# A change to a kernel

A Trainium2 kernel in raw Bass. Each change is traced through the code before it is run; then its result is given, and at the end why.

## The inputs

From the reference program:

~~~python
kernel_name = 'mk_decoder_preln_d2_seqx_r4_5f9f77'
~~~

The reference program's inputs, by name, type and shape:

~~~text
x: float32 [8, 112, 512]
ctx_2048: float32 [8, 375, 512]
mask_BxS2_ik0: int32 [8, 375]
mask_BxS2_bk0: bool [8, 375]
L0_attn_wq: float32 [512, 512]
L0_attn_bq: float32 [512]
L0_attn_wk: float32 [512, 512]
L0_attn_bk: float32 [512]
L0_attn_wv: float32 [512, 512]
L0_attn_bv: float32 [512]
L0_attn_wo: float32 [512, 512]
L0_attn_bo: float32 [512]
L0_xattn_Wq: float32 [512, 512]
L0_xattn_bq: float32 [512]
L0_xattn_Wk: float32 [512, 512]
L0_xattn_bk: float32 [512]
L0_xattn_Wv: float32 [512, 512]
L0_xattn_bv: float32 [512]
L0_xattn_Wo: float32 [512, 512]
L0_xattn_bo: float32 [512]
L0_xattn_ln_gamma: float32 [512]
L0_xattn_ln_beta: float32 [512]
L0_xattn_residual_scale: float32 []
L0_ffn_ln1_w: float32 [512]
L0_ffn_ln2_w: float32 [512]
L0_ffn_Wq: float32 [512, 4096]
L0_ffn_Wk: float32 [512, 512]
L0_ffn_Wv: float32 [512, 512]
L0_ffn_Wo: float32 [4096, 512]
L0_ffn_Wr: float32 [512, 32]
L0_ffn_expert_bias: float32 [32]
L0_ffn_Wg: float32 [32, 512, 256]
L0_ffn_Wu: float32 [32, 512, 256]
L0_ffn_Wd: float32 [32, 256, 512]
L0_ffn_Wsg: float32 [512, 256]
L0_ffn_Wsu: float32 [512, 256]
L0_ffn_Wsd: float32 [256, 512]
L1_attn_Wq: float32 [512, 512]
L1_attn_Wk: float32 [512, 512]
L1_attn_Wv: float32 [512, 512]
L1_attn_Wo: float32 [512, 512]
L1_attn_learnable_bias: float32 [32, 256]
L1_attn_softmax_offset: float32 [32]
L1_xattn_norm_w: float32 [512]
L1_xattn_wq: float32 [512, 512]
L1_xattn_wk: float32 [512, 512]
L1_xattn_wv: float32 [512, 512]
L1_xattn_wo: float32 [512, 512]
L1_xattn_wg: float32 [512, 512]
L1_ffn_w_gate: float32 [2048, 512]
L1_ffn_w_up: float32 [2048, 512]
L1_ffn_w_down: float32 [512, 2048]
~~~

## The kernel

This version passes the check below. Parts that the changes do not touch are left out, as marked.

~~~python
from collections import namedtuple
from contextlib import ExitStack, contextmanager
import numpy as np
import concourse.bass as bass
from concourse import mybir
F32 = mybir.dt.float32
F32R = mybir.dt.float32r
BF16 = mybir.dt.bfloat16
I32 = mybir.dt.int32
U8 = mybir.dt.uint8
ALU = mybir.AluOpType
ACT = mybir.ActivationFunctionType
AX_X = mybir.AxisListType.X
P = 128
B, S, D = 8, 112, 512
KC = D // P
T = B * S
NH = 2
HB = B // NH
HT = T // NH
S2 = 375
CK = 3
CW = S2 // CK
# ... lines 24 to 26 left out
E_MOE, TOPK, EI = 32, 8, 256
# ... lines 28 to 33 left out
HR = D + E_MOE
EW = 2 * KC * EI + NC * D
FFN = 2048
NG = 4
GQ = 8
# ... lines 39 to 48 left out
for _name, _w in (("count", P), ("before", S), ("steps", 2 * E_MOE), ("blocks", T // P), ("token", B), ("spare", 1)):
    MCONSTS[_name] = (_at, _w)
    _at += _w
NMCONST = _at
ROWS = {}
_at = 0
for _name, _w in (("a_bv", D), ("a_bo", D), ("x_bv", D), ("x_bo", D), ("gamma", D), ("beta", D),
                  ("ln1_w", D), ("ln2_w", D), ("norm_w", D), ("expert_bias", E_MOE),
                  ("offset", 32), ("res_scale", 1)):
# ... lines 58 to 63 stand in the diff
    def sem(n):
        taken.append(nc.alloc_semaphore(f"{name}_{n}"))
        return taken[-1]
    yield sem
    nc.clear_and_free_semaphores(taken)
    nc.all_engine_barrier()
class Early:
# ... lines 71 to 73 left out
    def add(self, src, raw, hi, lo):
        for pieces, piece in ((self.srcs, src), (self.raws, raw), (self.his, hi), (self.los, lo)):
            pieces.append(piece)
    def load(self, sp, loaded):
        for src, raw in zip(self.srcs, self.raws):
            sp.dma_start(raw, src).then_inc(loaded, 16)
    def split_high(self, act, loaded, hi_done):
        act.wait_ge(loaded, 16 * len(self.raws))
        for raw, hi in zip(self.raws, self.his):
            act.activation(hi, raw, ACT.Copy).then_inc(hi_done, 1)
    def split_low(self, pool, hi_done, lo_done):
        for n, (raw, hi, lo) in enumerate(zip(self.raws, self.his, self.los)):
            pool.wait_ge(hi_done, n + 1)
            pool.tensor_tensor(lo, raw, hi.bitcast(F32), ALU.subtract).then_inc(lo_done, 1)
def normalise(nc, g, name, src, kind, eps2=0.0, w=None, keep=None, early=None,
              first=False, ahead=()):
    with ExitStack() as ctx:
        def sb(n, shape):
            return ctx.enter_context(nc.sbuf_tensor(f"{name}_{n}", shape, F32))
        sem = ctx.enter_context(semaphores(nc, name))
# ... lines 94 to 96 left out
        stats = g.stats
# ... lines 98 to 103 left out
        stats_done, aggr_done, var_done, rstd_done, h_done = map(sem, ("stats", "aggr", "var", "rstd", "h"))
        ssq_done, ms_done, rrms_done, y_done = map(sem, ("ssq", "ms", "rrms", "y"))
        tr_done, hi_done, lo_done = map(sem, ("tr", "hi", "lo"))
        ready = h_done if kind == "ln" else y_done
        if early:
            early_in, early_hi, early_lo = map(sem, ("early_in", "early_hi", "early_lo"))
        block = ctx.enter_context(nc.Block())
        if early:
            @block.sync
            def _(sp):
                early.load(sp, early_in)
                for dst, src, arrived in ahead:
                    sp.dma_start(dst, src).then_inc(arrived, 16)
        @block.vector
        def _(dve):
            if kind != "rms":
                for b in range(B):
                    if first:
                        dve.bn_stats(stats[:, b, :], src[:, b, :]).then_inc(stats_done, 1)
                for b in range(B):
                    if first:
                        dve.wait_ge(stats_done, b + 1)
                    dve.bn_aggr(mv[:, b, :], stats[:, b, :]).then_inc(aggr_done, 1)
# ... lines 127 to 129 left out
                if kind == "ln_rms":
                    dve.tensor_tensor(ssq[:, :], rstd[:, :], rstd[:, :], ALU.mult).then_inc(ssq_done, 1)
# ... lines 132 to 189 left out
def mm3(pe, out, w_hi, w_lo, x_hi, x_lo, first, last):
    pe.matmul(out, w_hi, x_hi, start=first, stop=False)
    pe.matmul(out, w_hi, x_lo, start=False, stop=False)
    return pe.matmul(out, w_lo, x_hi, start=False, stop=last)
def project(nc, g, name, w_dram, M, out, weights, bias=None, scale=None, rope=None, value=None, also=None,
            early=None, meanwhile=None):
    with ExitStack() as ctx:
        def sb(n, shape, dt=F32):
            return ctx.enter_context(nc.sbuf_tensor(f"{name}_{n}", shape, dt))
        sem = ctx.enter_context(semaphores(nc, name))
        raw, w_hi, w_lo = weights
# ... lines 201 to 205 left out
            early_in, early_hi, early_lo = map(sem, ("early_in", "early_hi", "early_lo"))
        raw_in = [sem("raw_in0"), sem("raw_in1")]
# ... lines 208 to 210 left out
            turned = sb("turned", [P, 4, HT])
            cosd = sb("cosd", [P, 4, HT])
            swap_done, sin_done, cos_done = map(sem, ("swap", "sin", "cos"))
# ... lines 214 to 220 left out
        block = ctx.enter_context(nc.Block())
# ... lines 222 to 225 left out
        def tokens(ap):
            return ap.rearrange("p (b s) -> p b s", b=HB)
        def table(ap):
            return ap.unsqueeze(1).broadcast_to([P, HB, S])
# ... lines 230 to 255 left out
            def split_high(i, u):
                act.wait_ge(raw_in[u], 16 * i)
                act.activation(w_hi[:, u, :], raw[:, u, :], ACT.Copy).then_inc(hi_done, 1)
# ... lines 259 to 296 left out
            def split_low(i, u):
                pool.wait_ge(hi_done, 2 * i + u + 1)
                pool.tensor_tensor(w_lo[:, u, :], raw[:, u, :], w_hi[:, u, :].bitcast(F32),
                                   ALU.subtract).then_inc(lo_done, 1)
# ... lines 301 to 390 left out
def self_attention(nc, g, name, x, qT, kT, v, heads, scale, bias, wo_dram, tables_dram, wo_bias=None, sink=None, bias_in=None,
                   halves=None):
    SG = heads // 16
    N = B * SG
# ... lines 395 to 397 left out
        def sb(n, shape, dt=F32):
            return ctx.enter_context(nc.sbuf_tensor(f"{name}_{n}", shape, dt))
        sem = ctx.enter_context(semaphores(nc, name))
        wo = sb("wo", [P, KC, D])
        s_rows = sb("s_rows", [S, 2, 4, 4, NK])
        p_rows = sb("p_rows", [S, 2, 4, 4, NK])
        top = sb("top", [S, 2, 4, 4])
        pT = sb("pT", [NK, 4, 4, S])
# ... lines 406 to 413 left out
        ps_s, ps_t, ps_o, ps_y = g.bank[0:4], g.bank[4:6], g.bank[6], g.bank[7]
# ... lines 415 to 419 left out
        block = ctx.enter_context(nc.Block())
# ... lines 421 to 427 left out
        def _(sp):
            sp.dma_start(wo[:, :, :], wo_dram).then_inc(wo_in, 16)
            sp.dma_start(tables[:, :], tables_dram).then_inc(tables_in, 16)
# ... lines 431 to 450 left out
            def take_q(b):
                if b >= 2:
                    act.wait_ge(s_done, SG * (b - 1))
                for i in range(2):
                    act.activation(q_half[:, b % 2, i], qT[:, :, b * S:(b + 1) * S], ACT.Copy,
                                   scale=halves[:, i:i + 1]).then_inc(q_done, 1)
            def exponent(n, j):
                act.wait_ge(sub_done, 4 * n + j + 1)
                act.activation(p_rows[:, n % 2, j], p_rows[:, n % 2, j], ACT.Exp).then_inc(exp_done, 1)
# ... lines 460 to 509 left out
            def add(b):
                dve.wait_ge(y_done, b + 1)
                if wo_bias is not None:
                    dve.wait_ge(bo_done, b + 1)
                dve.tensor_tensor(x[:, b, :], ps_y[0:S, :], x[:, b, :], ALU.add).then_inc(add_done, 1)
# ... lines 515 to 582 left out
            def out_rows(b):
                pe.wait_ge(oT_done, b + 1)
                for k in range(KC):
                    y = pe.matmul(ps_y[0:S, :], oT[:, k, :], wo[:, k, :], start=(k == 0), stop=(k == KC - 1))
                y.then_inc(y_done, 1)
# ... lines 588 to 604 left out
def cross_attention(nc, g, name, x, qT, ctx_dram, context, w_hi, w_lo, wo_dram, kind, k_bias=None, v_bias=None,
# ... lines 606 to 609 left out
    with ExitStack() as ctx:
        def sb(n, shape, dt=F32):
            return ctx.enter_context(nc.sbuf_tensor(f"{name}_{n}", shape, dt))
        sem = ctx.enter_context(semaphores(nc, name))
# ... lines 614 to 616 left out
        kT = sb("kT", [P, 2, KC, S2P])
        v = sb("v", [CW, 2, CK, D])
        pT = sb("pT", [CW, 2, 4, CK, S])
# ... lines 620 to 627 left out
            stats = sb("stats", [S, 6])
# ... lines 629 to 635 left out
            p_rows = sb("p_rows", [S, 4, S2])
            n_top = sb("n_top", [S, H])
            den = sb("den", [S, 2, H])
            r_den = sb("r_den", [S, H])
# ... lines 640 to 643 left out
        ps_s, ps_kv, ps_o, ps_y = g.bank[0:4], g.bank[4:6], g.bank[6], g.bank[7]
        block = ctx.enter_context(nc.Block())
# ... lines 646 to 648 left out
        def _(sp):
            sp.dma_start(wo[:, :, :], wo_dram).then_inc(wo_in, 16)
            for b in range(1, B):
                if b > 1:
                    sp.wait_ge(c_lo_done, b - 1)
                sp.dma_start(c_raw[:, :, :], ctx_dram[b]).then_inc(c_in, 16)
        @block.gpsimd
        def _(pool):
            def split_low(b):
                pool.wait_ge(c_hi_done, b)
                pool.tensor_tensor(c_lo[b % 2][:, :, :], c_raw[:, :, :], c_hi[b % 2][:, :, :].bitcast(F32),
                                   ALU.subtract).then_inc(c_lo_done, 1)
# ... lines 661 to 680 left out
            def split_high(b):
                act.wait_ge(c_in, 16 * b)
                if b >= 2:
                    act.wait_ge(kv_mm, UN * (b - 1))
                act.activation(c_hi[b % 2][:, :, :], c_raw[:, :, :], ACT.Copy).then_inc(c_hi_done, 1)
# ... lines 686 to 856 left out
        def _(pe):
# ... lines 858 to 904 left out
            def turn(b, h):
                pe.wait_ge(exp_done, H * b + h + 1)
                for kc in range(CK):
                    t = pe.transpose(ps_s[h % 4][0:CW, kc * S:(kc + 1) * S], p_rows[:, h % 4, kc * CW:(kc + 1) * CW],
                                     g.const("ident")[0:S, 0:S])
                t.then_inc(t_done, 1)
            def values(b, c):
# ... lines 912 to 931 left out
                o.then_inc(pv_done, 1)
# ... lines 933 to 940 left out
            def out_rows(b):
                pe.wait_ge(oT_done, b + 1)
                for k in range(KC):
                    y = pe.matmul(ps_y[0:S, :], oT[:, k, :], wo[:, k, :], start=(k == 0), stop=(k == KC - 1))
                y.then_inc(y_done, 1)
# ... lines 946 to 960 left out
            def max_batch(b):
                for c in range(KC):
                    at = (0, 8, 12, 20)[c]
# ... lines 964 to 978 left out
                    project_part(b + 1, at + 2, at + 4)
                    if c + 1 < KC:
                        scores(b, c + 1)
                    values(b, c)
            project_part(0, 0, UN * KC)
            pe.wait_ge(wo_in, 16)
            if not clip:
                pe.wait_ge(one_set, 1)
            for b in range(B):
                if clip:
                    clip_batch(b)
                else:
                    max_batch(b)
# ... lines 992 to 1006 stand in the diff
        den = sb("den", [S, 2, 4])
# ... lines 1008 to 1164 stand in the diff
            return ctx.enter_context(nc.sbuf_tensor(f"{name}_{n}", shape, dt))
        sem = ctx.enter_context(semaphores(nc, name))
        mc = sb("consts", [P, NMCONST])
        y = sb("y", [S, B, D])
        hT = sb("hT", [P, KC, T])
        wr = sb("wr", [P, KC, E_MOE])
        shared = sb("shared", [P, EW])
# ... lines 1172 to 1175 left out
        scT = sb("scT", [E_MOE, T])
# ... lines 1177 to 1184 left out
        before = sb("before", [S, S], BF16)
# ... lines 1186 to 1190 left out
        first = sb("first", [S, E_MOE])
# ... lines 1192 to 1194 left out
        row = sb("row", [S, B, TOPK])
# ... lines 1196 to 1203 left out
        rows = sb("slot_rows", [P, 3, HR])
# ... lines 1205 to 1211 left out
        ps_gu, ps_a, ps_d, ps_t = g.bank[0:2], g.bank[2], g.bank[3:5], g.bank[5:7]
# ... lines 1213 to 1220 left out
        (consts_in, wr_in, shared_in, ring_in, rows_set, tail_set, share_set, sums_set) = map(sem, (
# ... lines 1222 to 1225 left out
        (zero_set, c16_done, aggr_done, sq_done, ms_done, rrms_done, y_done, tr_done, hT_done, x_done) = map(sem, (
            "zero", "c16", "aggr", "sq", "ms", "rrms", "y", "tr", "hT", "x"))
        (sc_done, scT_done, sct_done, sig_done, step, pos_done, nb_step, start_done, key_step, etab_mm, etab_done,
         or_done, list_done, idx_done) = map(sem, (
             "sc", "scT", "sct", "sig", "step", "pos", "nb_step", "start", "key_step", "etab_mm", "etab", "or",
             "list", "idx"))
        (gu_done, silu_done, prod_done, at_done, aT_done, dn_done, add_done) = map(sem, (
            "gu", "silu", "prod", "at", "aT", "dn", "add"))
        (bt_done, bT_done, yb_done) = map(sem, ("bt", "bT", "yb"))
        block = ctx.enter_context(nc.Block())
# ... lines 1236 to 1442 left out
            dve.tensor_copy(before[:, :], mconst("before")[0:S]).then_inc(c16_done, 1)
# ... lines 1444 to 1626 left out
        sem = ctx.enter_context(semaphores(nc, name))
# ... lines 1628 to 1630 left out
        block = ctx.enter_context(nc.Block())
# ... lines 1632 to 1634 left out
        def _(sp):
            for h in range(B // 2):
                sp.dma_start(x[:, 2 * h:2 * h + 2, :], pair(sums_dram[0], h)).then_inc(x_in[h], 16)
        @block.scalar
        def _(act):
            for h in range(B // 2):
                act.dma_start(t[:, 2 * h:2 * h + 2, :], pair(sums_dram[1], h)).then_inc(t_in[h], 16)
# ... lines 1642 to 1650 left out
def experts(nc, g, name, w_dram, E, acc, weights, shares_dram=None):
    U = NH * NC
    DT = NH * KC
    with ExitStack() as ctx:
        def sb(n, shape, dt=F32):
            return ctx.enter_context(nc.sbuf_tensor(f"{name}_{n}", shape, dt))
        sem = ctx.enter_context(semaphores(nc, name))
        raw, w_hi, w_lo = weights
# ... lines 1659 to 1665 left out
         zero) = map(sem, ("raw_in", "hi", "lo", "gu", "silu", "prod", "sh", "ah", "al", "d", "acc", "zero"))
        share_in = [sem("share_in0"), sem("share_in1")]
        block = ctx.enter_context(nc.Block())
# ... lines 1669 to 1693 left out
            def split_low(e, slot, i):
                pool.wait_ge(hi_done, NP_ * e + i + 1)
                pool.tensor_tensor(w_lo[:, slot, i * PW:(i + 1) * PW], raw[:, i * PW:(i + 1) * PW],
                                   w_hi[:, slot, i * PW:(i + 1) * PW].bitcast(F32), ALU.subtract).then_inc(lo_done, 1)
# ... lines 1698 to 1714 left out
            def split_high(e, slot, i):
                if i == 0:
                    act.wait_ge(raw_in, 16 * e)
                act.activation(w_hi[:, slot, i * PW:(i + 1) * PW], raw[:, i * PW:(i + 1) * PW], ACT.Copy).then_inc(hi_done, 1)
# ... lines 1719 to 1736 left out
            def add(e, t):
                for f in range(KC):
                    n = DT * e + KC * t + f
                    dve.wait_ge(d_done, n + 1 + D0)
                    dst = acc[:, f, t * HT:(t + 1) * HT]
                    dve.tensor_tensor(dst, ps_d[f][:, 0:HT], dst, ALU.add).then_inc(acc_done, 1)
# ... lines 1743 to 1764 left out
        def _(pe):
# ... lines 1766 to 1794 left out
            pe.sem_inc(d_done, D0)
            each_expert(pe, body)
            down(E - 1, (E - 1) % 2, 1)
def add_back(nc, g, name, x, acc, out=None):
    with semaphores(nc, name) as sem, nc.Block() as block:
        t_done, x_done, stored = map(sem, ("t", "x", "stored"))
        @block.tensor
        def _(pe):
            for b in range(B):
# ... lines 1804 to 1807 left out
                t.then_inc(t_done, 1)
        @block.vector
        def _(dve):
            for b in range(B):
                dve.wait_ge(t_done, b + 1)
                dve.tensor_tensor(x[:, b, :], g.bank[b % 4][0:S, :], x[:, b, :], ALU.add).then_inc(x_done, 1)
# ... lines 1814 to 1816 left out
        if out is not None:
            @block.sync
            def _(sp):
                for i in range(2):
                    sp.wait_ge(x_done, HB * (i + 1))
# ... lines 1822 to 1825 left out
def transposed(nc, g, name):
    with nc.sbuf_tensor(f"{name}_hT_hi", [P, KC, T], F32R) as hi, nc.sbuf_tensor(f"{name}_hT_lo", [P, KC, T], F32R) as lo:
        g.hT_hi, g.hT_lo = hi, lo
        yield
def flat(w):
    return w.rearrange("p i k n -> p (i k n)")
class Shared:
    pass
OutputNorm = namedtuple("OutputNorm", "rs bo_rs gamma beta")
def program(nc, a, out):
    with ExitStack() as ctx:
        def sb(n, shape, dt=F32):
            return ctx.enter_context(nc.sbuf_tensor(n, shape, dt))
# ... lines 1839 to 1849 stand in the diff
        y_valid = sb("y_valid", [CW, B * CK])
# ... lines 1851 to 1857 stand in the diff
        loaded = nc.alloc_semaphore("loaded")
# ... lines 1859 to 1864 stand in the diff
                sp.dma_start(x[:, :, :], a["x"].rearrange("b s d -> s b d")).then_inc(x_in, 16)
                sp.dma_start(consts[:, :], a["consts"]).then_inc(x_in, 16)
                sp.wait_ge(x_in, 32)
            @block.scalar
            def _(act):
                act.dma_start(pvec[:, :], a["pvec"]).then_inc(loaded, 16)
# ... lines 1871 to 1883 stand in the diff
                    dve.wait_ge(ready, 4)
                    dve.tensor_scalar(bo_rs[:, :], g.row("x_bo"), rs[:, 0:1], None, ALU.mult).then_inc(ready, 1)
                    dve.tensor_scalar(x_high[:, :], x_high[:, :], 50.0, None, ALU.subtract).then_inc(ready, 1)
        def weight_pair(st, name):
            return tuple(st.enter_context(nc.sbuf_tensor(f"{name}_{n}", [P, 2, KC * P], dt))
                         for n, dt in (("raw", F32), ("w_hi", F32R), ("w_lo", F32R)))
        def first_pair(w_dram, weights, reuses=False):
            return Early([w_dram[u] for u in range(2)], *([w[:, u, :] for u in range(2)] for w in weights), reuses)
        def context_parts(st, name):
            return tuple(st.enter_context(nc.sbuf_tensor(f"{name}_c_{n}", [P, KC, S2P], dt))
                         for n, dt in (("raw", F32), ("hi", F32R), ("lo", F32R)))
        def expert_weights(st, name):
            return (st.enter_context(nc.sbuf_tensor(f"{name}_raw", [P, EW], F32)),
                    st.enter_context(nc.sbuf_tensor(f"{name}_w_hi", [P, 2, EW], F32R)),
                    st.enter_context(nc.sbuf_tensor(f"{name}_w_lo", [P, 2, EW], F32R)))
        def first_expert(w_dram, weights):
            raw, w_hi, w_lo = weights
# ... lines 1901 to 1903 left out
        with ExitStack() as st:
            qk = st.enter_context(nc.sbuf_tensor("a_qk", [P, 2 * KC, T], F32))
            v = st.enter_context(nc.sbuf_tensor("a_v", [S, B, D], F32))
            with transposed(nc, g, "a"), ExitStack() as w:
                weights = weight_pair(w, "a")
# ... lines 1909 to 1912 left out
            causal = g.const("causal")[0:S].unsqueeze(1).broadcast_to([S, 4, S])
            self_attention(nc, g, "a_att", x, qk[:, 0:KC], qk[:, KC:2 * KC], v, 16, 32 ** -0.5, lambda sg, j: causal,
                           a["a_wo"], a["spread4"], wo_bias=g.row("a_bo")[0:S])
        with ExitStack() as st:
            q = st.enter_context(nc.sbuf_tensor("x_q", [P, KC, T], F32))
            kv_hi = st.enter_context(nc.sbuf_tensor("x_kv_hi", [P, 2, KC, D], F32R))
            kv_lo = st.enter_context(nc.sbuf_tensor("x_kv_lo", [P, 2, KC, D], F32R))
            context = context_parts(st, "x")
            with transposed(nc, g, "x"), ExitStack() as w:
                weights = weight_pair(w, "x")
                kv_raw = w.enter_context(nc.sbuf_tensor("x_kv_raw", [P, 2 * KC * D], F32))
                normalise(nc, g, "x_norm", x, "ln", early=first_pair(a["x_wq"], weights),
                          ahead=[(kv_raw[:, :], a["x_wkv"], x_kv_in),
                                 (context[0][:, :, :], a["ctxT"][0], x_ctx_in)])
                project(nc, g, "x_proj", a["x_wq"], KC, q, weights, bias=pvec[:, 8:12], scale=32 ** -0.5,
                        also=(a["x_wkv"], kv_raw, flat(kv_hi), flat(kv_lo), x_kv_in),
                        early=Early([a["ctxT"][0]], *([c[:, :, :]] for c in context), arrived=x_ctx_in))
            cross_attention(nc, g, "x_att", x, q, a["ctxT"], context, kv_hi, kv_lo, a["x_wo"], "clip", k_bias=pvec[:, 12:16],
# ... lines 1931 to 1936 stand in the diff
                kT = st.enter_context(nc.sbuf_tensor("f_kT", [P, NG, T], F32))
# ... lines 1938 to 1958 stand in the diff
        y_bias = ctx.enter_context(nc.sbuf_tensor("y_bias", [P, B * S2], BF16))
        with ExitStack() as st:
            qk = st.enter_context(nc.sbuf_tensor("b_qk", [P, 2 * KC, T], F32))
            v = st.enter_context(nc.sbuf_tensor("b_v", [S, B, 2 * D], F32))
            bias = st.enter_context(nc.sbuf_tensor("b_bias", [S, 32, S], F32))
            with transposed(nc, g, "b"), ExitStack() as w:
                weights = weight_pair(w, "b")
                y_mask_row = w.enter_context(nc.sbuf_tensor("y_mask_row", [P, B * S2], U8))
                def mask_to_bias(dve):
                    dve.wait_ge(y_mask_in, 16)
                    dve.tensor_scalar(y_bias[:, :], y_mask_row[:, :], 1.0, -NEG, ALU.subtract, ALU.mult)
                normalise(nc, g, "b_norm", x, "ln", early=first_pair(a["b_wqk"], weights),
# ... lines 1971 to 1977 left out
        with ExitStack() as st:
            q = st.enter_context(nc.sbuf_tensor("y_q", [P, KC, T], F32))
            gate = st.enter_context(nc.sbuf_tensor("y_gate", [S, B, D], F32))
            kv_hi = st.enter_context(nc.sbuf_tensor("y_kv_hi", [P, 2, KC, D], F32R))
            kv_lo = st.enter_context(nc.sbuf_tensor("y_kv_lo", [P, 2, KC, D], F32R))
            context = context_parts(st, "y")
            with transposed(nc, g, "y"), ExitStack() as w:
                weights = weight_pair(w, "y")
                kv_raw = w.enter_context(nc.sbuf_tensor("y_kv_raw", [P, 2 * KC * D], F32))
                normalise(nc, g, "y_norm", x, "ln_rms", eps2=1e-6, w=g.row("norm_w")[0:S], keep=gate,
                          early=first_pair(a["y_wq"], weights),
                          ahead=[(kv_raw[:, :], a["y_wkv"], y_kv_in),
                                 (context[0][:, :, :], a["ctxT"][0], y_ctx_in)])
                project(nc, g, "y_proj", a["y_wq"], KC, q, weights, scale=32 ** -0.5,
                        value=(a["y_wg"], gate, None, None, None), also=(a["y_wkv"], kv_raw, flat(kv_hi), flat(kv_lo), y_kv_in),
                        early=Early([a["ctxT"][0]], *([c[:, :, :]] for c in context), arrived=y_ctx_in))
            cross_attention(nc, g, "y_att", x, q, a["ctxT"], context, kv_hi, kv_lo, a["y_wo"], "max", mask_cols=y_valid,
                            mask_row=y_bias, gate=gate)
        with ExitStack() as st:
            acc = st.enter_context(nc.sbuf_tensor("z_acc", [P, KC, T], F32))
            with transposed(nc, g, "z"), ExitStack() as w:
                weights = expert_weights(w, "z")
# ... lines 2000 to 2029 left out
        at = np.arange(P) % half
# ... lines 2031 to 2034 left out
    for heads in (4, 8):
# ... lines 2036 to 2047 left out
    at = np.arange(P)
# ... lines 2049 to 2087 left out
    for n, keys, values in (("x_wkv", "L0_xattn_Wk", "L0_xattn_Wv"), ("y_wkv", "L1_xattn_wk", "L1_xattn_wv")):
# ... lines 2089 to 2106 left out
~~~

## The check

Each version is built for the chip and then run in the instruction-level simulator with its race detector on. The run must end, and the outputs must be finite and agree with the reference within bounds. A version can fail by a data race, a semaphore race, a deadlock, NaN or inf, wrong values, a read of memory that it has not written, or a refusal by the build. The simulator fills memory that was never written with NaN and refuses most reads of bytes that still belong to an earlier tile.

## Change 1, to the kernel above

~~~diff
--- before.py
+++ after.py
@@ -58,6 +58,7 @@
     ROWS[_name] = (_at, _w)
     _at += _w
 NROW = _at
+NROW0 = 6 * D
 @contextmanager
 def semaphores(nc, name):
     taken = []
@@ -992,15 +993,22 @@
             if not clip:
                 spread(B - 1)
             out_rows(B - 1)
-def group_attention(nc, g, name, x2, q, kT, v, grp, wo_hi, wo_lo, causal, early=None, row_stats=False):
+def group_attention(nc, g, name, x2, q, kT, v, weights, wq_dram, wo_dram, rope, causal):
+    N = NG * B
+    UG = NH * GQ
+    LEAD = 11
     W = 4 * S
+    PIECE = 2 * D
     scale = float(P) ** -0.5
     with ExitStack() as ctx:
         def sb(n, shape, dt=F32):
             return ctx.enter_context(nc.sbuf_tensor(f"{name}_{n}", shape, dt))
         sem = ctx.enter_context(semaphores(nc, name))
-        q_now = sb("q_now", [P, 2, 4, S])
-        v_now = sb("v_now", [S, P])
+        raw, w_hi, w_lo = weights
+        wo_raw = sb("wo_raw", [P, GQ * D])
+        wo_hi = sb("wo_hi", [P, GQ * D], F32R)
+        wo_lo = sb("wo_lo", [P, GQ * D], F32R)
+        turned = sb("turned", [P, 2, HT])
         p_rows = sb("p_rows", [S, 2, 4, S])
         pT = sb("pT", [S, 2, 4, S])
         top = sb("top", [S, 2, 4])
@@ -1008,157 +1016,308 @@
         r_den = sb("r_den", [S, 2, 4])
         oT_hi = sb("oT_hi", [P, 2, 4, S], F32R)
         oT_lo = sb("oT_lo", [P, 2, 4, S], F32R)
-        ps_s, ps_t, ps_o, ps_y = g.bank[0:2], g.bank[2:4], g.bank[4:6], g.bank[6:8]
-        (q_done, v_done, s_done, sr_done, top_done, sub_done, exp_done, den_done, r_done, pn_done, t_done, pT_done,
-         pv_done, oh_done, ol_done, y_done, add_done) = map(sem, (
-             "q", "v", "s", "sr", "top", "sub", "exp", "den", "r", "pn", "t", "pT", "pv", "oh", "ol", "y", "add"))
-        if early:
-            early_in, early_hi, early_lo = map(sem, ("early_in", "early_hi", "early_lo"))
+        ps_st, ps_q, ps_o, ps_y = g.bank[0:2], g.bank[2:4], g.bank[4:6], g.bank[6:8]
+        raw_in = [sem("raw_in0"), sem("raw_in1")]
+        (wh_done, wl_done, qm_done, swap_done, sin_done, cos_done, q_done) = map(sem, (
+            "wh", "wl", "qm", "swap", "sin", "cos", "q"))
+        (wo_in, wo_free, woh_done, wol_pool, wol_dve) = map(sem, ("wo_in", "wo_free", "woh", "wol_pool", "wol_dve"))
+        (s_done, sr_done, top_done, sub_done, exp_done, den_done, r_done, pn_done, t_done, pT_done, pv_done, oh_done, ol_done,
+         y_done, add_done) = map(sem, (
+             "s", "sr", "top", "sub", "exp", "den", "r", "pn", "t", "pT", "pv", "oh", "ol", "y", "add"))
         block = ctx.enter_context(nc.Block())
         def heads(ap):
             return ap[:, 0:W].rearrange("p (h s) -> p h s", h=4)
-        def each_batch(e, body):
-            body(0, True, 2)
-            with e.Fori(1, B - 2) as b:
-                body(b, False, 2)
-            body(B - 2, False, 1)
-            body(B - 1, False, 0)
-        if early:
-            @block.sync
-            def _(sp):
-                early.load(sp, early_in)
+        def tokens(ap):
+            return ap.rearrange("p (b s) -> p b s", b=HB)
+        def table(ap):
+            return ap.unsqueeze(1).broadcast_to([P, HB, S])
+        def unit_of(i):
+            return i // UG, i // GQ % NH, i % GQ
+        def unit_a(n):
+            return 2 * n + LEAD
+        def unit_b(n):
+            return 2 * n + LEAD + 1
+        def exists(i):
+            return i < NG * UG
+        def piece(p):
+            return slice(p * PIECE, (p + 1) * PIECE)
+        @block.sync
+        def _(sp):
+            def load_wo(grp):
+                if grp:
+                    sp.wait_ge(wol_pool, 2 * grp)
+                    sp.wait_ge(wol_dve, 2 * grp)
+                for p in range(4):
+                    sp.dma_start(wo_raw[:, piece(p)], wo_dram[grp, :, piece(p)]).then_inc(wo_in, 16)
+            for i in range(2, NG * UG):
+                grp, t, m = unit_of(i)
+                if i >= 4:
+                    sp.wait_ge(wl_done, i - 3)
+                sp.dma_start(raw[:, i % 2, :], wq_dram[grp, m]).then_inc(raw_in[i % 2], 16)
+                if i == 3:
+                    load_wo(0)
+                if i % UG == 2 and i > 2 and grp < NG:
+                    load_wo(grp)
         @block.gpsimd
         def _(pool):
+            def split_low(i):
+                if not exists(i):
+                    return
+                pool.wait_ge(wh_done, i - 1)
+                pool.tensor_tensor(w_lo[:, i % 2, :], raw[:, i % 2, :], w_hi[:, i % 2, :].bitcast(F32),
+                                   ALU.subtract).then_inc(wl_done, 1)
+            def sine(i):
+                if not exists(i):
+                    return
+                pool.wait_ge(swap_done, 2 * i + 2)
+                pool.tensor_tensor(tokens(turned[:, i % 2, :]), tokens(turned[:, i % 2, :]), table(rope[1]),
+                                   ALU.mult).then_inc(sin_done, 1)
+            def output_weights(grp):
+                for p in range(2):
+                    pool.wait_ge(woh_done, 4 * grp + p + 1)
+                    pool.tensor_tensor(wo_lo[:, piece(p)], wo_raw[:, piece(p)], wo_hi[:, piece(p)].bitcast(F32),
+                                       ALU.subtract).then_inc(wol_pool, 1)
             def subtract(n, u):
-                pool.wait_ge(top_done, n + 1)
+                pool.wait_ge(top_done, 2 * n + u + 1)
                 pool.tensor_tensor(p_rows[:, u], p_rows[:, u], top[:, u, :].unsqueeze(2).broadcast_to([S, 4, S]),
                                    ALU.subtract).then_inc(sub_done, 1)
             def probabilities(n, u):
-                pool.wait_ge(r_done, n + 1)
+                pool.wait_ge(r_done, 2 * n + u + 1)
                 pool.tensor_tensor(p_rows[:, u], p_rows[:, u], r_den[:, u, :].unsqueeze(2).broadcast_to([S, 4, S]),
                                    ALU.mult).then_inc(pn_done, 1)
-            def softmax(b):
-                for u in range(2):
-                    subtract(2 * b + u, u)
-                for u in range(2):
-                    probabilities(2 * b + u, u)
-            def body(b, first, left):
-                if left:
-                    softmax(b + 1)
-            softmax(0)
-            each_batch(pool, body)
-            if early:
-                early.split_low(pool, early_hi, early_lo)
+            for i in range(LEAD):
+                sine(i)
+                split_low(i + 2)
+                if i == 5:
+                    output_weights(0)
+                if i == GQ:
+                    subtract(0, 0)
+                    subtract(0, 1)
+            probabilities(0, 0)
+            probabilities(0, 1)
+            for n in range(N):
+                if n:
+                    sine(unit_b(n - 1))
+                    split_low(unit_b(n - 1) + 2)
+                sine(unit_a(n))
+                if n + 1 < N:
+                    for u in range(2):
+                        subtract(n + 1, u)
+                    for u in range(2):
+                        probabilities(n + 1, u)
+                split_low(unit_a(n) + 2)
+                if n and n % B == 0:
+                    output_weights(n // B)
         @block.scalar
         def _(act):
-            def take_q(b):
+            def split_high(i):
+                if not exists(i):
+                    return
+                act.wait_ge(raw_in[i % 2], 16 * (i // 2))
+                act.wait_ge(qm_done, i - 1)
+                act.activation(w_hi[:, i % 2, :], raw[:, i % 2, :], ACT.Copy).then_inc(wh_done, 1)
+            def swap(i):
+                if not exists(i):
+                    return
+                act.wait_ge(qm_done, i + 1)
+                if i >= 2:
+                    act.wait_ge(q_done, i - 1)
+                act.activation(turned[0:64, i % 2, :], ps_q[i % 2][64:P, 0:HT], ACT.Copy).then_inc(swap_done, 1)
+                act.activation(turned[64:P, i % 2, :], ps_q[i % 2][0:64, 0:HT], ACT.Copy).then_inc(swap_done, 1)
+            def output_weights(grp):
+                for p in range(4):
+                    act.wait_ge(wo_in, 16 * (4 * grp + 4))
+                    if grp and p < 3:
+                        act.wait_ge(wo_free, 3 * grp - 2 + p)
+                    elif grp:
+                        act.wait_ge(y_done, B * grp)
+                    act.activation(wo_hi[:, piece(p)], wo_raw[:, piece(p)], ACT.Copy).then_inc(woh_done, 1)
+            def exponent(n, u):
+                act.wait_ge(sub_done, 2 * n + u + 1)
+                act.activation(p_rows[:, u], p_rows[:, u], ACT.Exp).then_inc(exp_done, 1)
+            def turned_rows(n, u):
+                act.wait_ge(t_done, 2 * n + u + 1)
+                if n:
+                    act.wait_ge(pv_done, 2 * n - 1 + u)
+                act.activation(pT[:, u], heads(ps_st[u][0:S]), ACT.Copy).then_inc(pT_done, 1)
+            def heads_high(n, u):
+                act.wait_ge(pv_done, 2 * n + u + 1)
+                if n:
+                    act.wait_ge(y_done, n)
+                act.activation(oT_hi[:, u], heads(ps_o[u]), ACT.Copy).then_inc(oh_done, 1)
+            for i in range(LEAD):
+                swap(i)
+                split_high(i + 2)
+                if i == 4:
+                    output_weights(0)
+                if i == GQ + 1:
+                    exponent(0, 0)
+                    exponent(0, 1)
+            for n in range(N):
                 for u in range(2):
-                    act.activation(q_now[:, u], q[:, 4 * u:4 * u + 4, bass.ds(b * S, S)], ACT.Copy).then_inc(q_done, 1)
-            def take_v(b):
-                act.activation(v_now[:, :], v[:, bass.ds(b, 1), grp * P:(grp + 1) * P].squeeze(1), ACT.Copy
-                               ).then_inc(v_done, 1)
-            def exponents(b):
+                    turned_rows(n, u)
+                if n:
+                    swap(unit_b(n - 1))
+                    split_high(unit_b(n - 1) + 2)
+                swap(unit_a(n))
+                split_high(unit_a(n) + 2)
+                if n + 1 < N:
+                    for u in range(2):
+                        exponent(n + 1, u)
+                if n and n % B == 0:
+                    output_weights(n // B)
                 for u in range(2):
-                    act.wait_ge(sub_done, 2 * b + u + 1)
-                    act.activation(p_rows[:, u], p_rows[:, u], ACT.Exp).then_inc(exp_done, 1)
-            def body(b, first, left):
-                for u in range(2):
-                    act.wait_ge(t_done, 2 * b + u + 1)
-                    act.activation(pT[:, u], heads(ps_t[u][0:S]), ACT.Copy).then_inc(pT_done, 1)
-                if left:
-                    exponents(b + 1)
-                if left == 2:
-                    act.wait_ge(s_done, 2 * b + 4)
-                    take_q(b + 2)
-                for u in range(2):
-                    act.wait_ge(pv_done, 2 * b + u + 1)
-                    act.activation(oT_hi[:, u], heads(ps_o[u]), ACT.Copy).then_inc(oh_done, 1)
-                if left:
-                    take_v(b + 1)
-            take_q(0)
-            take_v(0)
-            exponents(0)
-            act.wait_ge(s_done, 2)
-            take_q(1)
-            each_batch(act, body)
-            if early:
-                early.split_high(act, early_in, early_hi)
+                    heads_high(n, u)
         @block.vector
         def _(dve):
-            def scale_mask_max(b):
+            def cosine(i):
+                if not exists(i):
+                    return
+                dve.wait_ge(qm_done, i + 1)
+                grp, t, m = unit_of(i)
+                if grp:
+                    dve.wait_ge(s_done, 2 * (B * (grp - 1) + HB * (t + 1)))
+                dve.tensor_tensor(tokens(q[:, m, t * HT:(t + 1) * HT]), tokens(ps_q[i % 2][:, 0:HT]), table(rope[0]),
+                                  ALU.mult).then_inc(cos_done, 1)
+            def put_q(i):
+                if not exists(i):
+                    return
+                grp, t, m = unit_of(i)
+                now = q[:, m, t * HT:(t + 1) * HT]
+                dve.wait_ge(sin_done, i + 1)
+                dve.wait_ge(cos_done, i + 1)
+                dve.tensor_tensor(now, now, turned[:, i % 2, :], ALU.add).then_inc(q_done, 1)
+            def output_weights(grp):
+                for p in range(2, 4):
+                    dve.wait_ge(woh_done, 4 * grp + p + 1)
+                    dve.tensor_tensor(wo_lo[:, piece(p)], wo_raw[:, piece(p)], wo_hi[:, piece(p)].bitcast(F32),
+                                      ALU.subtract).then_inc(wol_dve, 1)
+            def scale_mask_max(n, u):
+                dve.wait_ge(s_done, 2 * n + u + 1)
+                if n:
+                    dve.wait_ge(t_done, 2 * n - 1 + u)
+                dve.scalar_tensor_tensor(p_rows[:, u], heads(ps_st[u][0:S]), scale, causal, ALU.mult,
+                                         ALU.add).then_inc(sr_done, 1)
+                dve.wait_ge(sr_done, 2 * n + u + 1)
+                dve.tensor_reduce(top[:, u, :], p_rows[:, u], AX_X, ALU.max).then_inc(top_done, 1)
+            def denominator(n, u):
+                dve.wait_ge(exp_done, 2 * n + u + 1)
+                dve.tensor_reduce(den[:, u, :], p_rows[:, u], AX_X, ALU.add).then_inc(den_done, 1)
+                dve.wait_ge(den_done, 2 * n + u + 1)
+                dve.reciprocal(r_den[:, u, :], den[:, u, :]).then_inc(r_done, 1)
+            def add(n):
+                b = n % B
+                dve.wait_ge(y_done, n + 1)
+                if n >= B:
+                    dve.wait_ge(add_done, n - B + 1)
+                dve.tensor_tensor(x2[:, b, :], ps_y[n % 2][0:S, :], x2[:, b, :], ALU.add).then_inc(add_done, 1)
+                if n >= N - B:
+                    dve.wait_ge(add_done, n + 1)
+                    dve.bn_stats(g.stats[:, b, :], x2[:, b, :])
+            def heads_low(n, u):
+                dve.wait_ge(oh_done, 2 * n + u + 1)
+                dve.tensor_tensor(oT_lo[:, u], heads(ps_o[u]), oT_hi[:, u].bitcast(F32),
+                                  ALU.subtract).then_inc(ol_done, 1)
+            for i in range(LEAD):
+                cosine(i)
+                put_q(i)
+                if i == 6:
+                    output_weights(0)
+                if i == GQ:
+                    scale_mask_max(0, 0)
+                    scale_mask_max(0, 1)
+            denominator(0, 0)
+            denominator(0, 1)
+            for n in range(N):
+                if n:
+                    cosine(unit_b(n - 1))
+                    put_q(unit_b(n - 1))
+                cosine(unit_a(n))
+                if n + 1 < N:
+                    for u in range(2):
+                        scale_mask_max(n + 1, u)
+                put_q(unit_a(n))
+                if n + 1 < N:
+                    for u in range(2):
+                        denominator(n + 1, u)
+                if n:
+                    add(n - 1)
+                if n and n % B == 0:
+                    output_weights(n // B)
                 for u in range(2):
-                    dve.wait_ge(s_done, 2 * b + u + 1)
-                    dve.scalar_tensor_tensor(p_rows[:, u], heads(ps_s[u][0:S]), scale, causal, ALU.mult,
-                                             ALU.add).then_inc(sr_done, 1)
-                    dve.wait_ge(sr_done, 2 * b + u + 1)
-                    dve.tensor_reduce(top[:, u, :], p_rows[:, u], AX_X, ALU.max).then_inc(top_done, 1)
-            def denominator(n, u):
-                dve.wait_ge(exp_done, n + 1)
-                dve.tensor_reduce(den[:, u, :], p_rows[:, u], AX_X, ALU.add).then_inc(den_done, 1)
-                dve.wait_ge(den_done, n + 1)
-                dve.reciprocal(r_den[:, u, :], den[:, u, :]).then_inc(r_done, 1)
-            def add(n, b, u):
-                dve.wait_ge(y_done, n + 1)
-                dve.wait_ge(add_done, n + 2)
-                dve.tensor_tensor(x2[:, bass.ds(b, 1), :], ps_y[u][0:S, :].unsqueeze(1), x2[:, bass.ds(b, 1), :],
-                                  ALU.add).then_inc(add_done, 1)
-                if row_stats and u == 1:
-                    dve.wait_ge(add_done, n + 3)
-                    dve.bn_stats(g.stats[:, bass.ds(b, 1), :].squeeze(1), x2[:, bass.ds(b, 1), :].squeeze(1))
-            def body(b, first, left):
-                if left:
-                    scale_mask_max(b + 1)
-                for u in range(2):
-                    if not first:
-                        add(2 * b - 2 + u, b - 1, u)
-                    if left:
-                        denominator(2 * b + 2 + u, u)
-                for u in range(2):
-                    dve.wait_ge(oh_done, 2 * b + u + 1)
-                    dve.tensor_tensor(oT_lo[:, u], heads(ps_o[u]), oT_hi[:, u].bitcast(F32),
-                                      ALU.subtract).then_inc(ol_done, 1)
-            dve.sem_inc(add_done, 2)
-            scale_mask_max(0)
-            for u in range(2):
-                denominator(u, u)
-            each_batch(dve, body)
-            for u in range(2):
-                add(2 * B - 2 + u, B - 1, u)
+                    heads_low(n, u)
+            add(N - 1)
         @block.tensor
         def _(pe):
-            def scores(b):
+            def query(i):
+                if not exists(i):
+                    return
+                grp, t, m = unit_of(i)
+                if i >= 2:
+                    pe.wait_ge(wl_done, i - 1)
+                    pe.wait_ge(swap_done, 2 * i - 2)
+                    pe.wait_ge(cos_done, i - 1)
+                for k in range(KC):
+                    at = slice(k * P, (k + 1) * P)
+                    now = slice(t * HT, (t + 1) * HT)
+                    o = mm3(pe, ps_q[i % 2][:, 0:HT], w_hi[:, i % 2, at], w_lo[:, i % 2, at],
+                            g.hT_hi[:, k, now], g.hT_lo[:, k, now], k == 0, k == KC - 1)
+                o.then_inc(qm_done, 1)
+            def scores(n):
+                grp, b = divmod(n, B)
+                now = slice(b * S, (b + 1) * S)
+                pe.wait_ge(q_done, UG * grp + (GQ if b < HB else UG))
                 for u in range(2):
-                    pe.wait_ge(q_done, 2 * b + u + 1)
+                    if n:
+                        pe.wait_ge(pT_done, 2 * n - 1 + u)
                     for j in range(4):
-                        s = pe.matmul(ps_s[u][0:S, j * S:(j + 1) * S], q_now[:, u, j, :], kT[:, grp, bass.ds(b * S, S)],
+                        s = pe.matmul(ps_st[u][0:S, j * S:(j + 1) * S], q[:, 4 * u + j, now], kT[:, grp, now],
                                       start=True, stop=True)
                     s.then_inc(s_done, 1)
-            def out_rows(b):
+            def turn(n, u):
+                pe.wait_ge(pn_done, 2 * n + u + 1)
+                for j in range(4):
+                    t = pe.transpose(ps_st[u][0:S, j * S:(j + 1) * S], p_rows[:, u, j, :], g.const("ident")[0:S, 0:S])
+                t.then_inc(t_done, 1)
+            def values(n):
+                grp, b = divmod(n, B)
                 for u in range(2):
-                    pe.wait_ge(ol_done, 2 * b + u + 1)
-                    pe.wait_ge(add_done, 2 * b + u + 1)
-                    for j in range(4):
-                        at = slice((4 * u + j) * D, (4 * u + j + 1) * D)
-                        y = mm3(pe, ps_y[u][0:S, :], oT_hi[:, u, j, :], oT_lo[:, u, j, :], wo_hi[:, at], wo_lo[:, at],
-                                j == 0, j == 3)
-                    y.then_inc(y_done, 1)
-            def body(b, first, left):
+                    pe.wait_ge(pT_done, 2 * n + u + 1)
+                    if n:
+                        pe.wait_ge(ol_done, 2 * n - 1 + u)
+                    pe.matmul(ps_o[u][:, 0:W], v[:, b, grp * P:(grp + 1) * P], pT[:, u], start=True, stop=True
+                              ).then_inc(pv_done, 1)
+            def out_rows(n):
+                grp, b = divmod(n, B)
+                if n >= 2:
+                    pe.wait_ge(add_done, n - 1)
+                for h in range(GQ):
+                    if h % 4 == 0:
+                        pe.wait_ge(ol_done, 2 * n + h // 4 + 1)
+                    if b == 0 and h % 2 == 0:
+                        pe.wait_ge(wol_pool if h < 4 else wol_dve, 2 * grp + h // 2 % 2 + 1)
+                    at = slice(h * D, (h + 1) * D)
+                    y = mm3(pe, ps_y[n % 2][0:S, :], oT_hi[:, h // 4, h % 4, :], oT_lo[:, h // 4, h % 4, :],
+                            wo_hi[:, at], wo_lo[:, at], h == 0, h == GQ - 1)
+                    if b == B - 1 and h % 2 and h < GQ - 1:
+                        y.then_inc(wo_free, 1)
+                y.then_inc(y_done, 1)
+            for i in range(GQ + 1):
+                query(i)
+            scores(0)
+            for i in range(GQ + 1, LEAD):
+                query(i)
+            for n in range(N):
                 for u in range(2):
-                    pe.wait_ge(pn_done, 2 * b + u + 1)
-                    for j in range(4):
-                        t = pe.transpose(ps_t[u][0:S, j * S:(j + 1) * S], p_rows[:, u, j, :], g.const("ident")[0:S, 0:S])
-                    t.then_inc(t_done, 1)
-                if left:
-                    scores(b + 1)
-                if not first:
-                    out_rows(b - 1)
-                pe.wait_ge(v_done, b + 1)
-                for u in range(2):
-                    pe.wait_ge(pT_done, 2 * b + u + 1)
-                    pe.matmul(ps_o[u][:, 0:W], v_now[:, :], pT[:, u], start=True, stop=True).then_inc(pv_done, 1)
-            scores(0)
-            each_batch(pe, body)
-            out_rows(B - 1)
+                    turn(n, u)
+                query(unit_a(n))
+                if n + 1 < N:
+                    scores(n + 1)
+                if n:
+                    out_rows(n - 1)
+                values(n)
+                query(unit_b(n))
+            out_rows(N - 1)
 def moe(nc, g, name, x, x2, w, wr_dram, bias, consts_dram, w_dram, rows_dram, sums_dram):
     with ExitStack() as ctx:
         def sb(n, shape, dt=F32):
@@ -1839,11 +1998,14 @@
         g = Shared()
         g.bank = [ctx.enter_context(nc.psum_tensor(f"bank{i}", [P, 512], F32)) for i in range(8)]
         consts = sb("consts", [P, NCONST])
-        rows = sb("slot_rows", [P, NROW])
+        rows = sb("late_rows", [P, NROW - NROW0])
         pvec = sb("pvec", [P, 16])
         x = sb("x", [S, B, D])
         g.const = lambda n: consts[:, CONSTS[n][0]:CONSTS[n][0] + CONSTS[n][1]]
-        g.row = lambda n: rows[:, ROWS[n][0]:ROWS[n][0] + ROWS[n][1]]
+        def row(n):
+            at, width = ROWS[n]
+            return rows0[:, at:at + width] if at < NROW0 else rows[:, at - NROW0:at - NROW0 + width]
+        g.row = row
         x_mask = sb("x_mask", [CW, B * CK], I32)
         x_high = sb("x_high", [CW, B * CK])
         y_mask = sb("y_mask", [CW, B * CK], U8)
@@ -1851,7 +2013,6 @@
         g.ones = sb("ones", [P, 32])
         g.stats = sb("stats", [S, B, 6])
         rs = sb("rs", [P, 1])
-        bo_rs = sb("bo_rs", [P, D])
         m_rows = nc.dram_tensor("m_rows", (TROWS, HR), F32).ap()
         m_sums = [nc.dram_tensor(f"m_sum{i}", (TROWS, D), F32).ap() for i in range(2)]
         x_in = nc.alloc_semaphore("x_in")
@@ -1859,6 +2020,9 @@
         ready = nc.alloc_semaphore("ready")
         x_kv_in, x_ctx_in, y_kv_in, y_ctx_in, b_bias_in, y_mask_in = (
             nc.alloc_semaphore(n) for n in ("x_kv_in", "x_ctx_in", "y_kv_in", "y_ctx_in", "b_bias_in", "y_mask_in"))
+        first_two = ctx.enter_context(ExitStack())
+        rows0 = first_two.enter_context(nc.sbuf_tensor("early_rows", [P, NROW0], F32))
+        bo_rs = first_two.enter_context(nc.sbuf_tensor("bo_rs", [P, D], F32))
         with nc.Block() as block:
             @block.sync
             def _(sp):
@@ -1871,13 +2035,14 @@
                 act.dma_start(x_mask[:, :], a["x_mask"]).then_inc(loaded, 16)
                 act.dma_start(y_mask[:, :], a["y_mask"]).then_inc(loaded, 16)
                 act.wait_ge(x_in, 32)
-                act.dma_start(rows[:, :], a["rows"].partition_broadcast(P)).then_inc(loaded, 16)
+                act.dma_start(rows0[:, :], a["rows"][0:NROW0].partition_broadcast(P)).then_inc(loaded, 16)
+                act.dma_start(rows[:, :], a["rows"][NROW0:NROW].partition_broadcast(P)).then_inc(loaded, 16)
         def small_parts():
             with nc.Block() as block:
                 @block.vector
                 def _(dve):
                     dve.memset(g.ones[:, :], 1.0).then_inc(ready, 1)
-                    dve.wait_ge(loaded, 16 * 4)
+                    dve.wait_ge(loaded, 16 * 5)
                     dve.tensor_scalar(x_high[:, :], x_mask[:, :], 0.5, 100.0, ALU.is_gt, ALU.mult).then_inc(ready, 1)
                     dve.tensor_copy(y_valid[:, :], y_mask[:, :]).then_inc(ready, 1)
                     dve.tensor_scalar(rs[:, :], g.row("res_scale"), 0.0, 0.3, ALU.max, ALU.min).then_inc(ready, 1)
@@ -1931,6 +2096,7 @@
                             v_bias=g.row("x_bv")[0:CW], mask_cols=x_high,
                             norm=OutputNorm(rs=rs[0:S, 0:1], bo_rs=bo_rs[0:S, :], gamma=g.row("gamma")[0:S],
                                             beta=g.row("beta")[0:S]))
+        first_two.close()
         with nc.sbuf_tensor("f_x2", [S, B, D], F32) as x2:
             with ExitStack() as st:
                 v = st.enter_context(nc.sbuf_tensor("f_v", [S, B, D], F32))
@@ -1938,21 +2104,13 @@
                 weights = weight_pair(st, "f")
                 causal = g.const("causal")[0:S].unsqueeze(1).broadcast_to([S, 4, S])
                 rope = (g.const("cos128"), g.const("sin128"), 0)
-                with transposed(nc, g, "f"), ExitStack() as inner:
+                with transposed(nc, g, "f"):
                     normalise(nc, g, "f_norm", x, "ln_rms", eps2=1e-5, w=g.row("ln1_w")[0:S], keep=x2,
                               early=first_pair(a["f_wk"], weights))
                     project(nc, g, "f_k", a["f_wk"], NG, kT, weights, rope=rope, value=(a["f_wv"], v, NG, P, None),
                             early=first_pair(a["f_wq"][0], weights, reuses=True))
-                    q = inner.enter_context(nc.sbuf_tensor("f_q", [P, GQ, T], F32))
-                    wo_hi = inner.enter_context(nc.sbuf_tensor("f_wo_hi", [P, GQ * D], F32R))
-                    wo_lo = inner.enter_context(nc.sbuf_tensor("f_wo_lo", [P, GQ * D], F32R))
-                    for grp in range(NG):
-                        with nc.sbuf_tensor(f"f_wo_raw{grp}", [P, 2 * D], F32) as wo_raw:
-                            project(nc, g, f"f_q{grp}_proj", a["f_wq"][grp], GQ, q, weights, rope=rope,
-                                    also=(a["f_wo"][grp], wo_raw, wo_hi, wo_lo, None))
-                        group_attention(nc, g, f"f_att{grp}", x2, q, kT, v, grp, wo_hi, wo_lo, causal,
-                                        first_pair(a["f_wq"][grp + 1], weights) if grp + 1 < NG else None,
-                                        row_stats=grp + 1 == NG)
+                    with nc.sbuf_tensor("f_q", [P, GQ, T], F32) as q:
+                        group_attention(nc, g, "f_att", x2, q, kT, v, weights, a["f_wq"], a["f_wo"], rope, causal)
             moe(nc, g, "m", x, x2, g.row("ln2_w")[0:S], a["m_wr"], g.row("expert_bias")[0:S], a["m_consts"],
                 a["m_w"], m_rows, m_sums)
         sum_back(nc, g, "m_add", x, m_sums)
~~~

### Trace

1. The hunks in order.
   - `NROW0 = 6 * D`: new constant.
   - `group_attention`: rewritten from per-group to all 32 (group, batch) steps. It adds `raw/w_hi/w_lo`, `wo_raw/wo_hi/wo_lo`, `turned`. Banks: `ps_st` 0-1, `ps_q` 2-3, `ps_o` 4-5, `ps_y` 6-7. About 29 semaphores. All five engine bodies change.
   - `rows` is split into `late_rows` and `early_rows`. `g.row` chooses. `bo_rs` moves into `first_two`, closed after `x_att`. `loaded` goes from 4 to 5 DMAs.
   - The call site drops the per-group projections and allocates `f_q` inside `transposed`.

2. Rows. The first six names (`a_bv` to `beta`) are D wide each, 3072 = `NROW0`, so no row straddles. `loaded` receives pvec, x_mask, y_mask, rows0, rows = 5 × 16, and DVE waits `16 * 5`. Is an early row read after the close? The printed later uses are `ln1_w`, `ln2_w`, `norm_w`, `expert_bias`, all late. `bo_rs` is last read in `x_att`, before the close. Nothing allocated after `first_two` outlives it, so the close is LIFO.

3. Space in the new attention, bytes per partition: late_rows 6404, pvec 64, x, x2, v 49152, kT 14336, weights 12288, hT pair 28672, q 28672, wo three 49152, turned, p_rows and pT 10752, oT pair 7168, small tensors about 96 + 640. Total about 207400, plus `consts`, whose `NCONST` is left out. The Trainium skill gives about 208 KiB usable, 212992. The old `f_q` projection held rows 18692, bo_rs 2048, the same 49152 + 14336 + 12288 + 57344, wo 36864, and, if its rope buffers are the two printed, 14336: near 205900. Growth is about 1.5 KB. Some 5500 bytes remain for consts (room for 1390 columns; ident, causal and rope tables of 112 to 128 columns each are a fraction of that). The exact total cannot be formed, and the printed part fits.

4. Weight ring. SP loads i=2,3 freely, then i≥4 waits `wl_done, i - 3`, the count after `split_low(i-2)`. At i=4 that is 1. `raw_in[i % 2]` reaches 16*(i//2): 16 at i=2, 32 at i=4, 496 at i=62, with one DMA in flight per semaphore. `split_high(i)` waits `qm_done, i - 1`, the end of `query(i-2)`. `query(i)` waits `wl_done, i - 1`. Units 0 and 1 come from the `f_k` early pair. Closed.

5. Issue order of units. Lead covers 0..10, with splits up to 12. For n, ACT splits 2n+12 then 2n+13; n=0 splits only 13. Pool does the same. `query(2n+11)` needs `split_low(2n+11)`, at the end of Pool's trip n-1. `query(2n+12)` needs the one at the head of Pool's trip n (n=0: lead). Counts stay consecutive. Units above 63 are skipped on every engine.

6. Can `scores(n+1)` wait for a unit finished only behind `scale_mask_max(n+1)`? Before it DVE has finished units up to `unit_b(n-1)` = 2n+10, so `q_done` is 2n+11. n+1=8: needs 24, has 25. n+1=12: needs 32, has 33. n+1=28: needs 64 at n=27, has 65 nominal, capped at 64. At the start, `scores(0)` needs 8 and follows `query(8)`; DVE's first max comes after `put_q(8)`. `query(9)` and ACT's `swap(9)` need nothing later than that. No cycle.

7. Overwriting q. `cosine(16)` runs at DVE trip 3 and waits `s_done` ≥ 8, scores 0..3; `scores(3)` was issued at PE trip 2. `cosine(24)` at trip 7 waits 16, scores 0..7, issued by trip 6. `put_q` waits both `sin_done` and `cos_done`.

8. `turned` and `ps_q`. `swap(i)` waits `q_done, i - 1`, i.e. `put_q(i-2)`, the last reader. `query(i)` waits `swap_done, 2 * i - 2` and `cos_done, i - 1`, both readers of the bank from i-2. ACT's `swap(i)` and DVE's `cosine(i)` share only the wait `qm_done, i + 1` and read the same `ps_q[i % 2]`. The Trainium skill says two engines reading one bank and quadrant together raise a collision on silicon. No write is involved, so the data is not raced; whether the simulator's detector counts read against read is not shown. The rope lines of `project` are left out. This stays a risk.

9. Shared `ps_st`. `scores(n)` waits `pT_done, 2 * n - 1 + u`, the copy of the previous transpose. `turn(n,u)` waits `pn_done`, reached only through `sr_done`, the read of scores. `scale_mask_max(n,u)` overwrites `p_rows[u]` after `t_done, 2n-1+u`; that chain also passes the last readers of `top`, `den`, `r_den`. `pT` is rewritten after `pv_done, 2n-1+u`. Each bank's matmuls use start=True on disjoint columns and accumulate nothing across them.

10. `ps_o` and `oT`. `values(n)` waits `ol_done, 2n-1+u`. `heads_high` waits `y_done, n`. `heads_low` follows `oh_done`, so ACT and DVE are serial on one bank. `ps_y[n%2]`: `out_rows(n)` waits `add_done, n - 1`, i.e. `add(n-2)`. x2 row reuse waits `add_done, n - B + 1`. The stats wait `add_done, n + 1`.

11. Output weights. `load_wo(0)` is at i=3; later ones at i=18, 34, 50 wait `wol_pool` and `wol_dve` 2*grp, all readers of `wo_raw`. `wo_in` is waited only at full totals 64, 128, 192, 256. ACT at n=8 waits `wo_free` 1, 2, 3, then `y_done` 8. PE's `out_rows(7)` in its trip 8 increments after heads 1, 3, 5, and the Trainium skill says matmuls complete in order. Piece p is heads 2p and 2p+1. `out_rows(7)` needs `ol_done` 16 (DVE trip 7) and add_done 6, so no cycle. `out_rows(8)` in PE trip 9 waits `wol_pool` 3, 4 and `wol_dve` 3, 4, produced in trip 8. For g=3 the counts are `wo_free` 7, 8, 9, `y_done` 24.

12. Is there a cycle among ACT, DVE and Pool within a trip? ACT: `turned_rows(n)`, swaps, `exponent(n+1)`. The exponent needs Pool's subtract, then DVE's max, then `scores(n+1)`, which needs `pT_done(n)`, already issued. DVE `denominator(n+1)` needs that exponent, and Pool's probabilities need it. All point backward. At trip 8, DVE's `add(7)` precedes its output weights. Closed.

13. Legality. Pool touches only SBUF. DVE ops have at most one PSUM input. `wo_dram[grp, :, piece(p)]` assumes a [NG, P, 4096] layout; the host lines are left out.

14. Weighing. All counts agree, and no read lacks its writer. The riskiest new access is the rewrite of `wo_hi` under the last batch's matmuls, closed by `act.wait_ge(wo_free, 3 * grp - 2 + p)`. Remaining doubt is the unordered pair of reads on `ps_q` and the tight SBUF sum. The forecast is a pass.

Verdict before the run: it passes the check (chance of passing: 77 in 100).

### Result

The version failed with a data race.

~~~text
PsumBankConflict: PSUM bank conflict (core 0): Activation READ(bank2) and the earlier DVE READ(bank2) both use PSUM bank 2, partitions 64-95, and nothing orders them: the earlier instruction is DVE instruction #510 and engine Activation is only synchronized with DVE instructions through #509.
Prior Instruction I-7761 : DVE TensorTensor wait:S[f_att_qm]>=1 out=[dt.float32@f_q_set:[[7168, 128], [1, 448]]] in=[dt.float32@bank2_set:[[512, 128], [1, 448]], dt.float32@consts_set+466:[[698, 128], [0, 4], [1, 112]]] op=AluOpType.mult  update:S[f_att_cos]++1
Current Instruction I-6767 : ACT Activation wait:S[f_att_qm]>=1 out=[dt.float32@f_att_turned_set:[[896, 64], [1, 448]]] in=[dt.float32@bank2_set+32768:[[512, 64], [1, 448]], 0, 1, 0] func=ActivationFunctionType.Copy  update:S[f_att_swap]++1
~~~

## Trying a fix

Step 8 found this. DVE #510 is `cosine(0)`, the Activation read is the first half of `swap(0)`; both wait `f_att_qm` ≥ 1 and meet in bank 2, partitions 64-95. The repair must order the reads, so `cosine` waits for both halves of its `swap`.

~~~diff
--- before.py
+++ after.py
@@ -1175,4 +1175,5 @@
                     return
                 dve.wait_ge(qm_done, i + 1)
+                dve.wait_ge(swap_done, 2 * i + 2)
                 grp, t, m = unit_of(i)
                 if grp:
~~~

`swap(i)` makes increments 2i+1 and 2i+2, so both reads precede `cosine(i)`; the next `swap` on that bank follows `query(i+2)`, which waits for `cos_done`. The new risk is a cycle. Only `cosine(unit_a(n))` now waits earlier than `put_q` already did, and its `swap` needs DVE work of trip n-1 or of the head of trip n. No space is added. A hidden later fault is the main doubt. Chance of passing: 85 in 100.

The patched version passed the check.

The run confirms that `dve.wait_ge(swap_done, 2 * i + 2)` closes the conflict and brings no deadlock; the patched version was not run on a chip. It cures the fault and gives up the overlap of `swap(i)` with `cosine(i)`. The `qm_done` wait kept above it is now implied. "DVE work of trip n-1 or of the head of trip n" leaves out n=0, where `swap(11)` waits for `put_q(9)` of the lead.

## Why change 1 failed

The rule that decides is on the PSUM page of the Trainium skill: two engines must not access one bank and quadrant together, reads against reads included. That page measured a ScalarE read with a VectorE read raising `PSUM_COLLISION` on a chip, with readers mostly getting wrong data.

Before the change `group_attention` read the projected queries only from `q` in SBUF; the projection itself was in `project`, whose lines that read the banks are left out.

The trace in hindsight. Step 8 is the one that went wrong. It found the exact pair and cited the collision rule, then wrote "No write is involved, so the data is not raced" and left the pair as a risk; step 14 took the rewrite of `wo_hi` for the riskiest new access and forecast a pass.

The rule cited in the same step contradicted that: it counts reads against reads, so the absence of a write protects nothing. The two wait lines and the common `ps_q[i % 2]` settled the matter from printed code.

Step 10 shows what safe sharing looks like: `heads_low` waits `oh_done` before it reads `ps_o`. The failing version had no such line for `ps_q`.

The other doubt in step 14, space, did not bear out. The message prints 698 columns for `consts`, 2792 bytes, within the room for 1390 columns of step 3. The semaphore counts of steps 4 to 7 and 11 hold.

To carry over. When a change lets two of TensorE, ScalarE and VectorE access the same bank and quadrant of PSUM, look for a wait that puts one engine's access after the other's. A shared wait on the matmul is not an order between two readers, and two engines' reads of one bank and quadrant with no order between them are a fault.
